# A change to a kernel

A Trainium2 kernel in Tile for eight cores. Each change is traced through the code before it is run; then its result is given, and at the end why.

## The inputs

From the reference program:

~~~python
kernel_name = 'mk_macaron_d1_jaxref_r2_d80416'
_drawn_inputs = setup_float32
def setup_float32(seed: int=0):
    np.random.seed(seed)
    _w = jnp.asarray
    def _L0_attn_setup():
        import jax, jax.numpy as jnp
        import numpy as np
        BSZ, T, D, N, R = (2, 1024, 1024, 16, 128)
        key = jax.random.key(0)
        ks = jax.random.split(key, 5)
        x = jax.random.normal(ks[0], (BSZ, T, D), dtype=jnp.float32)
        W_xproj = jax.random.normal(ks[1], (R + 2 * N, D), dtype=jnp.float32) * 0.02
        W_dt = jax.random.normal(ks[2], (D, R), dtype=jnp.float32) * 0.02
        b_dt = jnp.exp(jax.random.uniform(ks[3], (D,), minval=np.log(0.001), maxval=np.log(0.1)).astype(jnp.float32))
        A_log = jax.random.normal(ks[4], (D, N), dtype=jnp.float32) * 0.01
        D_param = jnp.ones((D,), dtype=jnp.float32)
        return {'x': x, 'W_xproj': W_xproj, 'W_dt': W_dt, 'b_dt': b_dt, 'A_log': A_log, 'D_param': D_param}
    _L0_attn_in = _L0_attn_setup()
    def _L0_ffn_setup():
        import jax, jax.numpy as jnp
        import numpy as np
        TOPK = 4
        key = jax.random.key(0)
        k_x, k_a, k_b, k_w, k_bias = jax.random.split(key, 5)
        b, s, h, j, a, r = (4, 1024, 1024, 1024, 64, 16)
        x = jax.random.normal(k_x, (b, s, h), dtype=jnp.float32)
        A = jax.random.normal(k_a, (a, r, h), dtype=jnp.float32) * 0.02
        B = jax.random.normal(k_b, (a, j, r), dtype=jnp.float32) * 0.02
        W = jax.random.normal(k_w, (j, h), dtype=jnp.float32) * 0.02
        bias = jax.random.normal(k_bias, (j,), dtype=jnp.float32) * 0.02
        return {'x': x, 'A': A, 'B': B, 'W': W, 'bias': bias}
    _L0_ffn_in = _L0_ffn_setup()
    _d = {'L0_attn_x': _L0_attn_in['x'], 'L0_attn_W_xproj': _L0_attn_in['W_xproj'], 'L0_attn_W_dt': _L0_attn_in['W_dt'], 'L0_attn_b_dt': _L0_attn_in['b_dt'], 'L0_attn_A_log': _L0_attn_in['A_log'], 'L0_attn_D_param': _L0_attn_in['D_param'], 'L0_ffn_A': _L0_ffn_in['A'], 'L0_ffn_B': _L0_ffn_in['B'], 'L0_ffn_W': _L0_ffn_in['W'], 'L0_ffn_bias': _L0_ffn_in['bias']}
    _x0 = _d['L0_attn_x']
    _d['L0_attn_x'] = jax.random.normal(jax.random.fold_in(jax.random.key(0), 1), (2, 2048, 1024), dtype=_x0.dtype)
    del _x0
    return _d
def setup_float32(seed=0):
    import zlib
    import numpy as np
    out = dict(_drawn_inputs(seed))
    spreads = {'L0_attn_D_param': (1.0, 0.2)}
    factors = {'L0_attn_b_dt': 5.578, 'L0_attn_A_log': 8.0, 'L0_ffn_A': 3.11, 'L0_ffn_bias': 3.66}
    for name, (base, spread) in spreads.items():
        noise = np.random.default_rng([zlib.crc32(name.encode()), seed]).standard_normal(out[name].shape)
        drawn = base * np.exp(spread * noise) if base else spread * noise
        out[name] = jnp.asarray(drawn.astype(out[name].dtype))
    for name, factor in factors.items():
        out[name] = (out[name] * factor).astype(out[name].dtype)
    return out
def setup_inputs():
    return {k: jnp.asarray(v).astype(jnp.bfloat16) for k, v in setup_float32(0).items()}
~~~

## The kernel

This version passes the check below. Parts that the changes do not touch are left out, as marked.

~~~python
import heapq
from concourse import bass, mybir
BF = mybir.dt.bfloat16
F32 = mybir.dt.float32
ACT = mybir.ActivationFunctionType
ALU = mybir.AluOpType
AX = mybir.AxisListType
P = 128
D = 1024
KB = D // P
T = 2048
NS = 16
NE = 64
NR = 16
NCORE = 8
CH = 512
NCH = T // CH
TI = CH // NCORE
PAY = 3 * TI
GROUPS = [list(range(8))]
def input_shard_spec():
    quarter = ("core_a", "core_b")
    whole = ("core_a", "core_b", "hbm")
    return {
        "L0_attn_W_dt": (quarter, None),
        "L0_attn_b_dt": (quarter,),
        "L0_attn_A_log": (quarter, None),
        "L0_attn_D_param": (quarter,),
        "L0_ffn_A": (whole, None, None),
        "L0_ffn_W": (whole, None),
        "L0_ffn_B": (None, whole, None),
    }
class Planner:
    LAT = 0.2
    SCALE = {"PE": 1.2}
    def __init__(self, slots):
        self.free = dict(slots)
        self.ops = []
        self.last_w = {}
        self.readers = {}
        self.users = {}
    def op(self, eng, cost, prio, fn, r=(), w=(), alloc=(), lat=0.0):
        i = len(self.ops)
        deps = set()
        for k in r:
            if k in self.last_w:
                deps.add(self.last_w[k])
        for k in w:
            if k in self.last_w:
                deps.add(self.last_w[k])
            deps.update(self.readers.get(k, ()))
        for k in r:
            self.readers.setdefault(k, []).append(i)
        for k in w:
            self.last_w[k] = i
            self.readers[k] = []
        for k in set(r) | set(w):
            self.users.setdefault(k, set()).add(i)
        deps.discard(i)
        engs = dict(zip(eng, cost)) if isinstance(eng, tuple) else {eng: cost}
        self.ops.append((engs, prio, fn, deps, list(alloc), lat, set(r) | set(w), isinstance(eng, tuple)))
    def run(self):
        ops, n = self.ops, len(self.ops)
        succ = [[] for _ in range(n)]
        need = [len(o[3]) for o in ops]
        for i, o in enumerate(ops):
            for d in o[3]:
                succ[d].append(i)
        pool_of = {k: p for o in ops for p, k in o[4]}
        left = {k: len(u) for k, u in self.users.items()}
        done_at = {}
        ran_on = {}
        waiting = {}
        def enlist(i):
            for e in ops[i][0]:
                waiting.setdefault(e, []).append(i)
        for i in range(n):
            if need[i] == 0:
                enlist(i)
        busy = {}
        events = [0.0]
        order = []
        ends = []
        t = 0.0
        eps = 1e-6
        while True:
            while ends and ends[0][0] <= t + eps:
                _, i = heapq.heappop(ends)
                for k in ops[i][6]:
                    left[k] -= 1
                    if left[k] == 0 and k in pool_of:
                        self.free[pool_of[k]] += 1
            for eng in list(waiting):
                while eng == "NET" or busy.get(eng, 0.0) <= t + eps:
                    best = None
                    for i in waiting[eng]:
                        o = ops[i]
                        if len(o[0]) > 1 and eng != "POOL" and busy.get("POOL", 0.0) < t + 0.6:
                            continue
                        if len(o[0]) > 1 and eng != "POOL" and sum(len(ops[j][0]) > 1 for j in waiting["POOL"]) < 3:
                            continue
                        if any(done_at[d] + (0.0 if ran_on[d] == eng != "NET" else self.LAT) > t + eps for d in o[3]):
                            continue
                        if any(self.free[p] <= 0 for p, _ in o[4]):
                            continue
                        if best is None or (o[1], i) < (ops[best][1], best):
                            best = i
                    if best is None:
                        break
                    o = ops[best]
                    for e in o[0]:
                        waiting[e].remove(best)
                    for p, _ in o[4]:
                        self.free[p] -= 1
                    end = t + o[0][eng] * self.SCALE.get(eng, 1.0)
                    busy[eng] = end
                    ran_on[best] = eng
                    done_at[best] = end + o[5]
                    order.append((best, (eng,) if o[7] else ()))
                    heapq.heappush(ends, (end + o[5], best))
                    for x in (end, end + o[5], end + o[5] + self.LAT):
                        heapq.heappush(events, x)
                    for j in succ[best]:
                        need[j] -= 1
                        if need[j] == 0:
                            enlist(j)
            if len(order) == n:
                break
            while events and events[0] <= t + eps:
                heapq.heappop(events)
            if not events:
                stuck = sorted({(i, ops[i][1]) for e in waiting for i in waiting[e]})
                raise RuntimeError(f"plan is stuck: {stuck[:20]} {self.free}")
            t = events[0]
        self.length = t
        return order
def kernel(tc, ins, outs):
    nc = tc.nc
    out = outs[0]
    x = ins["L0_attn_x"]
    pid = nc.sync.partition_id()
    with (
        tc.tile_pool(name="const", bufs=1) as const,
        tc.tile_pool(name="dram", bufs=2, space=bass.MemoryType.DRAM) as dram,
        tc.tile_pool(name="pffn", bufs=2, space=bass.MemoryType.PSUM) as pffn,
        tc.tile_pool(name="pbu", bufs=2, space=bass.MemoryType.PSUM) as pbu,
        tc.tile_pool(name="py", bufs=2, space=bass.MemoryType.PSUM) as py,
        tc.tile_pool(name="xres", bufs=2) as xres,
        tc.tile_pool(name="ffn", bufs=2) as ffn,
        tc.tile_pool(name="x1p", bufs=4) as x1p,
        tc.tile_pool(name="exch", bufs=2) as exch,
        tc.tile_pool(name="scan", bufs=2) as scan,
    ):
        def load_x(c):
            xt = xres.tile([P, D], BF, name="xin")
            for b in range(2):
                nc.sync.dma_start(
                    out=xt[b * TI:(b + 1) * TI, :],
                    in_=x[b, bass.ds(c * CH + pid * TI, TI), :],
                )
            return xt
        AT = const.tile([P, NCORE, KB, P], BF, name="AT")
        WT = const.tile([P, NCORE, KB, P], BF, name="WT")
        BT = const.tile([P, NCORE, KB, P], BF, name="BT")
        WxT = const.tile([P, KB, 160], BF, name="WxT")
        WdtT = const.tile([P, 2, P], BF, name="WdtT")
        ident = const.tile([P, P], BF, name="ident")
        ident2 = const.tile([P, P], BF, name="ident2")
        bias0 = const.tile([P, D], BF, name="bias0")
        row0 = const.tile([P, P], BF, name="row0")
        Aneg = const.tile([P, 2, NS], F32, name="Aneg")
        bdt = const.tile([P, 2], F32, name="bdt")
        diagD = const.tile([P, 2, P], BF, name="diagD")
        mhalf = const.tile([P, 1], F32, name="mhalf")
        dAs = [const.tile([P, 4, CH], F32, name=f"dA{i}") for i in range(2)]
        def stage():
            t = scan.tile([P, NCORE, 4, TI], BF, name="Cbc", bufs=4)
            return t[:].rearrange("p R n i -> p (R n i)")
        AW, Braw, own01, own2x = stage(), stage(), stage(), stage()
        zeros = stage()[:, 0:512]
        nc.vector.memset(zeros, 0.0)
        Araw, Wraw = AW[:, 0:D], AW[:, D:2 * D]
        owns = [t.rearrange("p (k m) -> p k m", m=P) for t in (own01[:, 0:D], own01[:, D:2 * D], own2x[:, 0:D])]
        Wx0 = own2x[:, D:2 * D]
        nc.sync.dma_start(out=Araw, in_=ins["L0_ffn_A"].rearrange("a r h -> (a r) h"))
        nc.sync.dma_start(out=Wraw, in_=ins["L0_ffn_W"][:, :])
        xin = {0: load_x(0)}
        Bf = ins["L0_ffn_B"].rearrange("a j r -> a (j r)")
        nc.sync.dma_start(out=Braw[0:NE, :], in_=Bf)
        nc.sync.dma_start(out=Braw[NE:P, 0:P * NR - 1], in_=Bf[:, 1:])
        nc.vector.memset(bias0[:], 0.0)
        Wx1 = const.tile([32, D], BF, name="Wx1")
        Wd = const.tile([P, 2, P], BF, name="Wd")
        small = const.tile([P, 2, NS + 2], BF, name="small")
# ... lines 195 to 199 left out
        nc.sync.dma_start(out=small[:, :, NS + 1], in_=ins["L0_attn_D_param"].rearrange("(c p) -> p c", p=P))
        nc.sync.dma_start(out=bias0[0:1, :], in_=ins["L0_ffn_bias"][None, :])
        xin[1] = load_x(1)
        nc.gpsimd.memset(ident[:], 1.0)
        nc.gpsimd.affine_select(
            out=ident[:], in_=ident[:], pattern=[[1, P]], compare_op=ALU.is_equal,
            fill=0.0, base=0, channel_multiplier=-1,
        )
        nc.gpsimd.tensor_scalar_mul(ident2[:], ident[:], 2.0)
        nc.gpsimd.memset(mhalf[:], -0.5)
        nc.vector.memset(row0[:], 0.0)
        nc.vector.memset(row0[0:1, :], 1.0)
        for t in dAs:
            nc.gpsimd.memset(t[:, :, 0:1], 0.0)
        env = {}
        slots = {"acc": 2, "pbu": 2, "yp": 2, "h": 4, "hc": 4, "Cbc": 4, "diagB": 3, "U": 3, "xin": 2,
                 "x1": 4, "ffn": 2, "xn": 1, "xT": 1, "sq": 1, "vsb": 1, "mvec": 1, "rv": 1, "rvT": 1, "x2": 1,
                 "x3": 1, "pay": 1, "bcs": 1, "delta": 2, "dx": 1, "dxT": 2, "ypay": 2, "st": 2, "ev": 2}
        pl = Planner(slots)
        add = pl.op
        V, A, E, G, N = "DVE", "ACT", "PE", "POOL", "NET"
        def tile(key, pool, shape, dt, name, **kw):
            env[key] = pool.tile(shape, dt, name=name, **kw)
            return env[key]
        def tpn(fast):
            return "pbu" if fast else "acc"
        def tp_tile(key, fast, shape, dt=BF):
            return tile(key, pbu if fast else pffn, shape, dt, "bu" if fast else "acc")
        def transposes(u, ktp, ksrc, get, prio, fast, w=()):
            def go(ks):
                if ks[0] == 0:
                    t = tile(ktp, pbu, [P, 2, KB, P], BF, "bu") if fast else tile(ktp, pffn, [P, KB, P], BF, "acc")
                    env["half", ktp] = [t[:, 0, 0:4], t[:, 1, 0:4]] if fast else [t[:, 0:4], t[:, 4:]]
                for k in ks:
                    nc.tensor.transpose(env["half", ktp][k // 4][:, k % 4, :], get(k), ident[:])
            if fast:
                add(E, 0.25, prio, lambda: go((0, 1, 2, 3)), r=[ksrc, (ksrc, 0)], w=[ktp, (ktp, 0)], alloc=[("pbu", ktp)])
                add(E, 0.25, prio, lambda: go((4, 5, 6, 7)), r=[ksrc, (ksrc, 1), ktp], w=[(ktp, 1), *w])
            else:
                add(E, 0.5, prio, lambda: go(range(KB)), r=[ksrc], w=[ktp, (ktp, 0), (ktp, 1), *w], alloc=[("acc", ktp)])
        def layernorm(u, src, prio, fast, seq=(), tfast=None):
            seq = list(seq)
            tfast = fast if tfast is None else tfast
            kx, kst, ktp = ("xn", u), ("lnst", u), ("lntp", u)
            def small(key):
                tile(("mv", u), ffn, [P, 2], F32, "mvar", bufs=3)
                tile(("rstd", u), ffn, [P, 1], F32, "rstd", bufs=3)
                tile(("nm", u), ffn, [P, 1], F32, "nm", bufs=3)
            if fast:
                def stats(s):
                    if s == 0:
                        small(u)
                        env["st", u] = ffn.tile([P, 2, 6], F32, name="st")
                    st = env["st", u]
                    nc.vector.bn_stats(st[:, s, :], env[src][:, s * 512:(s + 1) * 512])
                    if s == 1:
                        nc.vector.bn_aggr(env["mv", u][:], st[:])
                        nc.vector.tensor_scalar_add(env["rstd", u][:], env["mv", u][:, 1:2], 1e-5)
                add(V, 0.6, prio, lambda: stats(0), r=[(src, 0)] + seq, w=[kst])
                add(V, 0.9, prio, lambda: stats(1), r=[src, (src, 1)], w=[kst])
            else:
                def s1():
                    small(u)
                    tile(kx, ffn, [P, D], BF, "xn", bufs=1)
                    nc.scalar.activation(env[kx][:], env[src][:], ACT.Copy, accum_out=env["mv", u][:, 0:1])
                add(A, 1.04, prio, s1, r=[src] + seq, w=[kst, kx], alloc=[("xn", kx)])
                add(V, 0.07, prio, lambda: nc.vector.tensor_scalar_mul(env["nm", u][:], env["mv", u][:, 0:1], -1.0 / D),
                    w=[kst])
                add(A, 1.13, prio, lambda: nc.scalar.activation(
                    env[kx][:], env[src][:], ACT.Square, bias=env["nm", u][:], accum_out=env["mv", u][:, 1:2]),
                    r=[src], w=[kst, kx])
                def s2():
                    nc.vector.tensor_scalar(env["rstd", u][:], env["mv", u][:, 1:2], 1.0 / D, 1e-5, ALU.mult, ALU.add)
                    nc.vector.tensor_scalar_mul(env["mv", u][:, 0:1], env["mv", u][:, 0:1], 1.0 / D)
                add(V, 0.14, prio, s2, w=[kst])
            add(G, 0.51, prio - 2, lambda: nc.gpsimd.tensor_tensor(env["rstd", u][:], env["rstd", u][:], mhalf[:], ALU.pow),
                w=[kst])
            def norm():
                if fast:
                    tile(kx, ffn, [P, D], BF, "xn", bufs=1)
                nc.vector.tensor_scalar(env[kx][:], env[src][:], env["mv", u][:, 0:1], env["rstd", u][:],
                                        ALU.subtract, ALU.mult)
            add(V, 0.46, prio, norm, r=[src, kst], w=[kx], alloc=[("xn", kx)] if fast else [])
            transposes(u, ktp, kx, lambda k: env[kx][:, k * P:(k + 1) * P], prio, tfast)
            return ktp
        def copy_halves(key, dkey, mk, prio, fast, post=()):
            if fast:
                def go_a():
                    mk()
                    nc.scalar.copy(env[dkey][:, 0:4], env["half", key][0])
                add(A, 0.48, prio, go_a, r=[(key, 0), key], w=[dkey, (dkey, 0)], alloc=list(post))
                add(V, 0.33, prio, lambda: nc.vector.tensor_copy(env[dkey][:, 4:], env["half", key][1]),
                    r=[(key, 1), key, dkey], w=[(dkey, 1)])
            else:
                def go():
                    mk()
                    nc.scalar.copy(env[dkey][:], env[key][:])
                add(A, 0.9, prio, go, r=[(key, 0), (key, 1), key], w=[dkey, (dkey, 0), (dkey, 1)], alloc=list(post))
        def ffn_ops(u, src, dst, mkdst, dalloc, prio, dp, fast, after=()):
            step = [prio]
            def nx():
                step[0] += dp
                return step[0]
            ktp = layernorm((u, 0), src, prio, fast or u == ("f", 1), ["ffnseq", *after], fast)
            kxT = ("xT", u)
            copy_halves(ktp, kxT, lambda: tile(kxT, ffn, [P, KB, P], BF, "xT", bufs=1), nx(), fast, [("xT", kxT)])
# ... lines 306 to 310 left out
                def vec(k0, s=s, kv=kv):
                    if k0 == 0:
                        tile(kv, pffn, [P, 512], F32, "acc")
                    for k in range(k0, k0 + 4):
                        rhs = AT[:, :, k, s * 64:(s + 1) * 64].rearrange("p R (r a) -> p r R a", r=8)
                        nc.tensor.matmul(env[kv][:], env[kxT][:, k, :], rhs, start=(k == 0), stop=(k == KB - 1))
# ... lines 317 to 319 left out
                def sqf(s=s, kv=kv, hr=hr):
                    if s == 0:
                        tile(ksq, ffn, [P, NR, NE], F32, "sq", bufs=1)
                        tile(kvs, ffn, [P, NR, NE], BF, "vsb", bufs=1)
                    nc.scalar.activation(env[ksq][:, hr].rearrange("p r a -> p (r a)"), env[kv][:], ACT.Square)
                    if not fast:
                        nc.scalar.copy(env[kvs][:, hr].rearrange("p r a -> p (r a)"), env[kv][:])
# ... lines 327 to 333 left out
            def n2f(h):
                if h == 0:
                    tile(km, ffn, [P, NE], BF, "mask")
                    env["n2", u] = ffn.tile([P, 2, NE], F32, name="n2")
                nc.vector.tensor_reduce(env["n2", u][:, h], env[ksq][:, 8 * h:8 * h + 8].rearrange("p r a -> p a r"),
                                        AX.X, ALU.add)
            def maskf():
                n2 = env["n2", u][:, 0]
                nc.vector.tensor_tensor(n2, n2, env["n2", u][:, 1], ALU.add)
                m8 = ffn.tile([P, 8], F32, name="m8")
                nc.vector.max(m8[:], n2)
                nc.vector.tensor_scalar(env[km][:], n2, m8[:, 3:4], 0.25, ALU.is_ge, ALU.mult)
            def vsum(rs):
                if rs.start == 0:
                    env["mvec", u] = ffn.tile([P, NR, NE], BF, name="mvec", bufs=1)
                    tile(kv_, ffn, [P, NR], F32, "v")
                n = rs.stop - rs.start
                nc.vector.tensor_tensor(env["mvec", u][:, rs], env[kvs][:, rs],
                                        env[km][:].unsqueeze(1).to_broadcast([P, n, NE]), ALU.mult)
                nc.vector.tensor_reduce(env[kv_][:, rs], env["mvec", u][:, rs], AX.X, ALU.add)
            def rvf(e, rs):
                if rs.start == 0:
                    tile(krv, ffn, [P, NR, NE], BF, "rv", bufs=1)
                n = rs.stop - rs.start
                (nc.vector if e == V else nc.gpsimd).tensor_tensor(
                    env[krv][:, rs], env[km][:].unsqueeze(1).to_broadcast([P, n, NE]),
                    env[kv_][:, rs].unsqueeze(2).to_broadcast([P, n, NE]), ALU.mult)
# ... lines 361 to 374 left out
            def base_ops(s):
                def base(k0):
                    sl = slice(s * 512, (s + 1) * 512)
                    if k0 == 0:
# ... lines 379 to 382 left out
                        else:
                            env[kacc[s]] = pffn.tile([P, 512], F32, name="acc")[:]
# ... lines 385 to 404 left out
            copy_halves(ktp2, krT, lambda: tile(krT, ffn, [P, KB, P], BF, "rvT", bufs=1), step[0], fast, [("rvT", krT)])
# ... lines 406 to 409 left out
                def up(k0, s=s):
                    for k in range(k0, k0 + 4):
                        nc.tensor.matmul(env[kacc[s]], env[krT][:, k, :], BT[:, 4 * s:4 * s + 4, k, :], start=False,
                                         stop=(k == KB - 1))
                for k0 in (0, 4):
                    add(E, 0.9, step[0], lambda k0=k0, up=up: up(k0), r=[krT, (krT, k0 // 4), "BT"], w=[kacc[s]] + ([("wt", u)] if fast else []))
                def out_half(s=s):
                    sl = slice(s * 512, (s + 1) * 512)
                    if s == 0:
                        mkdst()
                    if fast and s:
                        nc.vector.tensor_scalar_mul(env[dst][:, sl], env[kacc[s]], 0.5)
                    else:
                        nc.scalar.mul(env[dst][:, sl], env[kacc[s]], 0.5)
# ... lines 424 to 427 left out
        def first(c, prio, dp, fast=False, after=()):
            kin, kx1 = ("xin", c), ("x1", c)
            if c >= 2:
                def ld():
                    env[kin] = load_x(c)
# ... lines 433 to 438 left out
            p += dp
            def pay(b):
                if b == 0:
                    tile(kpay, exch, [P, 4, 2, PAY], BF, "pay", bufs=1)
                for bb in range(2):
                    q = slice(2 * b, 2 * b + 2)
                    (nc.vector.tensor_copy if fast and b else nc.scalar.copy)(
                        env[kpay][:, q, bb, 0:2 * TI].rearrange("p q (c i) -> p q c i", c=2),
                        env["half", ktp][b][:, :, bb * TI:(bb + 1) * TI].rearrange("p (q c) i -> p q c i", c=2))
# ... lines 448 to 450 left out
            def proj(j):
                if j == 0:
                    pz = tile(kpz, pbu, [P, 2, 512], F32, "bu") if fast else tile(kpz, pffn, [P, 2, P], F32, "acc")
                    env["z", c] = [pz[:, h, 0:P] for h in range(2)]
                off = 32 * j
                for k in range(KB):
                    q, cc = divmod(k, 2)
                    nc.tensor.matmul(env["z", c][j], WxT[:, k, off:off + P], env[kpay][:, q, :, cc * TI:(cc + 1) * TI],
                                     start=(k == 0), stop=(k == KB - 1))
# ... lines 460 to 462 left out
            def rest(j):
                zz = env["z", c][j].rearrange("p (b i) -> p b i", b=2)
                if j == 0:
                    nc.scalar.copy(env[kpay][:, :, :, 2 * TI:], zz.unsqueeze(1).to_broadcast([P, 4, 2, TI]))
                else:
                    tile(kb, exch, [P, 4, 2, TI], BF, "bcs", bufs=1)
                    (nc.vector.tensor_copy if fast else nc.scalar.copy)(
                        env[kb][96:128], zz[96:128].unsqueeze(1).to_broadcast([32, 4, 2, TI]))
            add(A, 0.48, p, lambda: rest(0), r=[kpz, (kpz, 0)], w=[kpay])
            add(V if fast else A, 0.48, p, lambda: rest(1), r=[kpz, (kpz, 1)], w=[kb], alloc=[("bcs", kb)])
            def send():
                U = tile(kU, exch, [P, NCORE, PAY], BF, "U", bufs=3)
                bcd = tile(("bcd", c), dram, [NCORE, 32, TI], BF, "bcd", bufs=NCH)
                with tc.collective(replica_groups=GROUPS, shared_outs=[U[:], bcd[:]], sems=2, stream=f"x{c}") as cc:
                    n1 = cc.remote_dma_broadcast_einops(
                        bcd[:], env[kb][96:128].rearrange("p q b f -> p (q b) f"), remote_sem=cc.sems[1],
                        rearrange="R p S f -> S R p f")
                    n0 = cc.remote_dma_broadcast_einops(
                        U[:], env[kpay][:].rearrange("p q b f -> p (q b) f"), remote_sem=cc.sems[0],
                        rearrange="R p S f -> S p R f")
                    cc.wait_inc(cc.sems[0], n0, acquire=[U[:]])
                    cc.wait_inc(cc.sems[1], n1, acquire=[bcd[:]])
# ... lines 485 to 490 left out
            def ldB():
                BTt = tile(kBT, scan, [NS, NCORE, TI], BF, "BTt")
                nc.sync.dma_start(out=BTt[:], in_=env["bcd", c][:, 0:NS, :].rearrange("R n i -> n R i"))
            add(N, 0, p, ldB, r=[("bcd", c)], w=[kBT], lat=2.2)
            def dproj(ch):
                if ch == 0:
                    tile(kpz, pbu, [P, 2, CH], F32, "bu")
                nc.tensor.matmul(env[kpz][:, ch, :], WdtT[:, ch, :], env[kU][:, :, 2 * TI:], start=True, stop=True)
# ... lines 499 to 501 left out
            def sp(chs):
                if chs[0] == 0:
                    tile(kd, scan, [P, 2, CH], F32, "delta")
                for ch in chs:
                    nc.scalar.activation(env[kd][:, ch, :], env[kpz][:, ch, :], ACT.Softplus, bias=bdt[:, ch:ch + 1])
# ... lines 507 to 515 left out
                def dec():
                    d = tile(kdd, scan, [P, 2, NS], F32, "dec")
                    for ch in range(2):
                        nc.scalar.activation(d[:, ch, :], Aneg[:, ch, :], ACT.Exp, scale=env[kd][:, ch, 0:1])
                    tile(("inc", c), scan, [P, 2, NS], BF, "inc")
                add(A, 0.4, p, dec, r=[kd], w=[kdd])
            kb, kBt = ("tpb", c), ("Bt", c)
            def trB():
                t = tp_tile(kb, fast, [P, 4, NS])
                f = env[kBT][:].rearrange("n R i -> n (R i)")
                for tb in range(4):
                    nc.tensor.transpose(t[:, tb, :], f[:, tb * P:(tb + 1) * P], ident[0:NS, 0:NS])
            add(E, 0.1, p, trB, r=[kBT], w=[kb], alloc=[(tpn(fast), kb)])
            def cpB():
                tile(kBt, scan, [P, 4, NS], BF, "Bt")
                (nc.vector.tensor_copy if fast else nc.scalar.copy)(env[kBt][:], env[kb][:])
            add(V if fast else A, 0.1, p, cpB, r=[kb], w=[kBt])
            ktd, kdT = ("tdx", c), ("dxT", c)
            def mul(e, ch):
                if ch == 0:
                    tile(kdx, scan, [P, 2, CH], BF, "dx", bufs=1)
                (nc.vector if e == V else nc.gpsimd).tensor_tensor(
                    env[kdx][:, ch, :].rearrange("p (R i) -> p R i", R=NCORE),
                    env[kd][:, ch, :].rearrange("p (R i) -> p R i", R=NCORE),
                    env[kU][:, :, ch * TI:(ch + 1) * TI], ALU.mult)
            def trD(ch):
                if ch == 0:
                    t = tile(ktd, pbu, [P, 2, 8, P], BF, "bu") if fast else tile(ktd, pffn, [P, 2, 4, P], BF, "acc")
                    env["dh", c] = [t[:, 0, 0:4], t[:, 1, 0:4]]
                for tb in range(4):
                    nc.tensor.transpose(env["dh", c][ch][:, tb, :], env[kdx][:, ch, tb * P:(tb + 1) * P], ident[:])
            def cpD(ch):
                if ch == 0:
                    tile(kdT, scan, [P, 2, 4, P], BF, "dxT")
                (nc.vector.tensor_copy if fast else nc.scalar.copy)(env[kdT][:, ch], env["dh", c][ch])
# ... lines 551 to 563 left out
            def ldC():
                Cbc = tile(kC, scan, [P, NCORE, 4, TI], BF, "Cbc", bufs=4)
                nc.sync.dma_start(
                    out=Cbc[:].rearrange("p R n i -> p R (n i)"),
                    in_=env["bcd", c][:, NS + n0:NS + n0 + 4, :].rearrange("R n i -> R (n i)").unsqueeze(0)
                    .to_broadcast([P, NCORE, 4 * TI]))
            add("CDMA", 1.6, p, ldC, r=[("bcd", c)], w=[kC], alloc=[("Cbc", kC)], lat=2.2)
            def dg(tb):
                if tb == 0:
                    tile(kD, scan, [P, 4, 4, P], BF, "diagB", bufs=3)
                nc.gpsimd.affine_select(
                    out=env[kD][:, tb], in_=env["Bt", c][:, tb, n0:n0 + 4].unsqueeze(2).to_broadcast([P, 4, P]),
                    pattern=[[0, 4], [1, P]], compare_op=ALU.is_equal, fill=0.0, base=0, channel_multiplier=-1)
# ... lines 577 to 607 left out
                        def exps(ch=ch, n0=n0, dA=dA):
                            for j in range(2):
                                nc.scalar.activation(dA[:, j, 1:], env[kd][:, ch, 1:], ACT.Exp,
                                                     scale=Aneg[:, ch, n0 + j:n0 + j + 1])
                        add(A, 1.23, p, exps, r=[kd, (kd, ch), "Aneg"], w=[kA])
                        def bu(ch=ch, n0=n0, kbu=kbu, kD=kD):
                            t = tile(kbu, pbu, [P, 2, CH], F32, "bu")
                            for j in range(2):
                                for tb in range(4):
                                    nc.tensor.matmul(t[:, j, tb * P:(tb + 1) * P], env[kdT][:, ch, tb, :],
                                                     env[kD][:, tb, (n0 + j) % 4, :], start=True, stop=(tb > 0 or c == 0))
                                    if tb == 0 and c > 0:
                                        nc.tensor.matmul(t[:, j, 0:1], ident[:], env["inc", c][:, ch, n0 + j:n0 + j + 1],
                                                         start=False, stop=True)
                        add(E, 0.6, p - 3 * dp, bu, r=[kdT, (kdT, ch), kD] + ([("inc", c, ch, g)] if c else []), w=[kbu, "buseq"], alloc=[("pbu", kbu)])
                        def sc(dA=dA, kbu=kbu, kh=kh, khc=khc):
                            tile(khc, scan, [P, 2, CH], BF, "hc", bufs=4)
                            h = tile(kh, scan, [P, 2, CH], BF, "h", bufs=4)
                            nc.vector.tensor_tensor_scan(
                                h[:].rearrange("p j t -> p (j t)"), dA.rearrange("p j t -> p (j t)"),
                                env[kbu][:].rearrange("p j t -> p (j t)"), 0.0, ALU.mult, ALU.add)
                        add(V, 2.2, p, sc, r=[kA, kbu], w=[kh, khc], alloc=[("h", kh), ("hc", khc)])
                        if c + 1 < NCH:
                            def keep(ch=ch, n0=n0, kh=kh):
                                if ch == 0 and n0 == 0:
                                    tile(kst, scan, [P, 2, NS], F32, "hstate")
                                nc.scalar.copy(env[kst][:, ch, n0:n0 + 2], env[kh][:, :, CH - 1])
# ... lines 635 to 637 left out
                        def cm(e, j, n0=n0, kh=kh, khc=khc, kC=kC):
                            (nc.vector if e == V else nc.gpsimd).tensor_tensor(
                                env[khc][:, j, :].rearrange("p (R i) -> p R i", R=NCORE),
                                env[kh][:, j, :].rearrange("p (R i) -> p R i", R=NCORE),
                                env[kC][:, :, (n0 + j) % 4, :], ALU.mult)
# ... lines 643 to 646 left out
                        def ysum(n0=n0, khc=khc, ky=ky, ch=ch):
                            if n0 == 0:
                                tile(ky, py, [P, CH], F32, "yp")
                                nc.tensor.matmul(env[ky][:], diagD[:, ch, :], env["U", c][:, :, ch * TI:(ch + 1) * TI],
                                                 start=True, stop=False)
                            for j in range(2):
                                nc.tensor.matmul(env[ky][:], ident[:], env[khc][:, j, :], start=False, stop=(n0 + j == NS - 1))
# ... lines 654 to 658 left out
                def yev(ky=ky, kyp=kyp, ch=ch):
                    tile(kyp, exch, [P, NCORE, TI], BF, f"ypay{ch}", bufs=1)
                    nc.scalar.copy(env[kyp][:], env[ky][:].rearrange("p (S i) -> p S i", S=NCORE))
                add(A, 0.48, p, yev, r=[ky], w=[kyp, ("yslot", ch)])
                def ysend(kyp=kyp, ch=ch):
                    yr = tile(("yr", c, ch), exch, [P, NCORE, TI], BF, f"yr{ch}")
                    with tc.collective(replica_groups=GROUPS, shared_outs=[yr[:]], sems=1, stream=f"y{c}{ch}") as cc:
                        ni = cc.remote_dma_broadcast_einops(yr[:], env[kyp][:], remote_sem=cc.sems[0],
                                                            rearrange="R p S f -> S p R f")
                        cc.wait_inc(cc.sems[0], ni, acquire=[yr[:]])
                add(N, 0, p, ysend, r=[kyp, ("yslot", ch)], w=[("yr", c, ch)], lat=2.8)
        def second(c, p, dp, fast=False, after=()):
            kx2, kx3 = ("x2", c), ("x3", c)
            ka = [("yacc", c, s) for s in range(2)]
            for s in range(2):
                def ya(s=s):
                    acc = tile(ka[s], pffn, [P, 512], F32, "acc")
                    nc.tensor.matmul(acc[:], ident[:], env["x1", c][:, s * 512:(s + 1) * 512], start=True, stop=False)
                    for k in range(4):
                        kk = s * 4 + k
                        nc.tensor.matmul(acc[:, k * P:(k + 1) * P],
                                         env["yr", c, kk % 2][:].rearrange("p (q b) i -> p q (b i)", b=2)[:, kk // 2],
                                         ident[:], start=False, stop=(k == 3))
                add(E, 0.45, p, ya, r=[("x1", c), ("yr", c, 0), ("yr", c, 1), *after], w=[ka[s]], alloc=[("acc", ka[s])])
                def ev(s=s):
                    if s == 0:
                        tile(kx2, ffn, [P, D], BF, "x2", bufs=1)
                    sl = slice(s * 512, (s + 1) * 512)
                    (nc.vector.tensor_copy if fast and s else nc.scalar.copy)(env[kx2][:, sl], env[ka[s]][:])
                add(V if fast and s else A, 0.5, p, ev, r=[ka[s]], w=[kx2, (kx2, s)], alloc=[] if s else [("x2", kx2)])
            if fast:
                warm(6, [ka[1]], [], 2, p)
            p = ffn_ops(("s", c), kx2, kx3, lambda: tile(kx3, ffn, [P, D], BF, "x3", bufs=1), [("x3", kx3)], p + dp, dp, fast, after)
            for s in range(2):
                kev = ("ev", c, s)
                def gather(s=s, kev=kev):
                    sl = slice(s * 512, (s + 1) * 512)
                    ev = tile(kev, exch, [P, NCORE, 512], BF, "ev", bufs=2)[:]
                    with tc.collective(replica_groups=GROUPS, shared_outs=[ev], sems=1, stream=f"o{c}{s}") as cc:
                        n0 = cc.remote_dma_broadcast_einops(ev, env[kx3][:, sl], remote_sem=cc.sems[0],
                                                            repeat="R p f -> S p R f")
                        cc.wait_inc(cc.sems[0], n0, acquire=[ev])
                    for b in range(2):
                        for h in range(2):
                            (nc.scalar if fast and b else nc.sync).dma_start(
                                out=out[b, c * CH:(c + 1) * CH, sl].rearrange("(R i) d -> i R d", R=NCORE)[:, 4 * h:4 * h + 4],
                                in_=ev[b * TI:(b + 1) * TI, 4 * h:4 * h + 4])
                add("ODMA", 6.2, p, gather, r=[(kx3, s)], w=[kev], alloc=[("ev", kev)], lat=3.0)
        def weights():
            for i, (raw, key) in enumerate(((Araw, "AT"), (Wraw, "WT"), (Braw, "BT"))):
                kr, kt, ko = ("raw", i), ("wtp", i), ("own", i)
                add(N, 0, -900, lambda: None, w=[kr], lat=4.0 + 0.8 * i)
                dst = (AT, WT, BT)[i]
                if i < 2:
                    def tr(i=i, raw=raw, kt=kt):
                        t = tile(kt, pbu, [P, KB, P], BF, "bu")
                        for h in range(KB):
                            nc.tensor.transpose(t[:, h, :], raw[:, h * P:(h + 1) * P], ident[:])
                    add(E, 0.86, -900 + i, tr, r=[kr], w=[kt], alloc=[("pbu", kt)])
                    def ev(h, i=i, kt=kt):
                        fn = nc.vector.tensor_copy if h else nc.scalar.copy
                        hs = slice(4 * h, 4 * h + 4)
                        if i == 0:
                            fn(owns[0][:, hs].rearrange("p k (r a) -> p k r a", r=NR),
                               env[kt][:, hs].rearrange("p k (a r) -> p k r a", r=NR))
                        else:
                            fn(owns[1][:, hs], env[kt][:, hs])
                    for h in range(2):
                        add(V if h else A, 0.5, -900 + i, lambda h=h, ev=ev: ev(h), r=[kt], w=[(ko, h), (*ko, h)])
                else:
                    add(V, 1.13, -890, lambda: nc.vector.tensor_copy(
                        owns[2], Braw.rearrange("p (j k e) -> p k j e", k=KB, e=2)[:, :, :, 0]),
                        r=[kr, ("own", 1, 0), ("own", 1, 1)], w=[(ko, 0), (ko, 1)])
                def send(i=i, dst=dst):
                    with tc.collective(replica_groups=GROUPS, shared_outs=[dst[:]], sems=1, stream=f"w{i}") as cc:
                        n = cc.remote_dma_broadcast_einops(
                            dst[:].rearrange("p R k m -> p R (k m)"), owns[i].rearrange("p k m -> p (k m)"),
                            remote_sem=cc.sems[0], repeat="R p f -> S p R f")
                        cc.wait_inc(cc.sems[0], n, acquire=[dst[:]])
                add("WDMA", 5.83, -900 + i, send, r=[(ko, 0), (ko, 1)], w=[key], lat=2.0)
        def smalls(p):
            add(N, 0, p, lambda: None, w=["wx"], lat=7.5)
            for h0 in range(0, KB, 4):
                k = ("wxtp", h0)
                def tr(h0=h0, k=k):
                    t = tile(k, pbu, [P, 4, 160], BF, "bu")
                    for h in range(4):
                        nc.tensor.transpose(t[:, h, 0:P], Wx0[:, (h0 + h) * P:(h0 + h + 1) * P], ident[:])
                        nc.tensor.transpose(t[:, h, P:160], Wx1[:, (h0 + h) * P:(h0 + h + 1) * P], ident[0:32, 0:32])
                add(E, 1.3, p, tr, r=["wx"], w=[k], alloc=[("pbu", k)])
                add(A, 0.6, p, lambda h0=h0, k=k: nc.scalar.copy(WxT[:, h0:h0 + 4, :], env[k][:]), r=[k], w=["WxT"])
            def trd():
                t = tile("wdtp", pbu, [P, 2, P], BF, "bu")
                for c in range(2):
                    nc.tensor.transpose(t[:, c, :], Wd[:, c, :], ident[:])
            add(E, 0.2, p, trd, r=["wx"], w=["wdtp"], alloc=[("pbu", "wdtp")])
            def rest():
                nc.vector.tensor_copy(WdtT[:], env["wdtp"][:])
                nc.vector.tensor_copy(bdt[:], small[:, :, NS])
                for c in range(2):
                    nc.vector.tensor_scalar_mul(diagD[:, c, :], ident[:], small[:, c, NS + 1:NS + 2])
            add(V, 0.6, p, rest, r=["wdtp"], w=["WdtT"])
            def ae():
                env["aexp"] = const.tile([P, 2, NS], F32, name="aexp")
                nc.scalar.activation(env["aexp"][:], small[:, :, 0:NS], ACT.Exp)
            add(A, 0.15, p, ae, r=["wx"], w=["aexp"])
            add(V, 0.1, p, lambda: nc.vector.tensor_scalar_mul(Aneg[:], env["aexp"][:], -1.0), r=["aexp"], w=["Aneg"])
        def warm(n, r, w, tag, prio):
            kt = ("warm", tag)
            def go(i):
                if i == 0:
                    tile(kt, pffn, [P, 512], F32, "acc")
                for _ in range(2):
                    nc.tensor.matmul(env[kt][:], row0[:], zeros, start=True, stop=True)
            for i in range(n):
                add(E, 0.8, prio, lambda i=i: go(i), r=r, w=[kt] + (w if i == n - 1 else []),
                    alloc=[] if i else [("acc", kt)])
        for c in range(2):
            env["xin", c] = xin[c]
        weights()
        smalls(-150)
        add(N, 0, 0, lambda: None, w=["zero"], lat=1.5)
        warm(12, ["zero"], [], 0, -600)
        first(0, -800, 1, fast=True)
        def preload():
            nc.scalar.activation(env["aexp"][:, 0, 0:1], bdt[:, 0:1], ACT.Softplus)
        add(A, 1.4, -750, preload, r=["WdtT", "Aneg", ("pay", 0), (("pay", 0), 0)], w=["aexp"])
        prep(0, -700, 1, fast=True)
        def at(i):
            c, idx = divmod(i, 16)
            return [("h", c, idx // 2 % 2, idx // 4 * 2 + idx % 2)]
        first(1, 1, 0.3, after=[("pay", 0)])
        prep(1, 0, 0.1)
        main(0, 0, 1)
        first(2, 4, 1.5, after=at(4))
        prep(2, 22, 0.1)
        main(1, 16, 1)
        second(0, 18, 1.5, after=at(17))
        first(3, 34, 0.3, after=at(18))
        prep(3, 38, 0.1)
        main(2, 32, 1)
        second(1, 36, 0.3, after=at(39))
        main(3, 48, 1)
        second(2, 48, 1.5)
        warm(4, ["last"], [], 1, 0)
        second(3, 64, 1, fast=True)
        order = pl.run()
        eng = mybir.EngineType
        with tc.manual_schedule(engines={eng.PE, eng.Activation, eng.DVE}):
            for i, e in order:
                fn = pl.ops[i][2]
                fn(*e)
~~~

## The check

Each version is built for the chip and then run in the instruction-level simulator with its race detector on. The run must end, and the outputs must be finite and agree with the reference within bounds. A version can fail by a data race, a semaphore race, a deadlock, NaN or inf, wrong values, a read of memory that it has not written, or a refusal by the build. The simulator fills memory that was never written with NaN and refuses most reads of bytes that still belong to an earlier tile. Tile gives a tile its slot at its first write; tiles of one tag take their slots in the order in which the code first writes them, while other ready work may be reordered; a deadlock over slots is found when the kernel is built.

## Change 1, to the kernel above

~~~diff
--- before.py
+++ after.py
@@ -1,4 +1,3 @@
-import heapq
 from concourse import bass, mybir
 BF = mybir.dt.bfloat16
 F32 = mybir.dt.float32
@@ -30,110 +29,54 @@
         "L0_ffn_W": (whole, None),
         "L0_ffn_B": (None, whole, None),
     }
-class Planner:
-    LAT = 0.2
-    SCALE = {"PE": 1.2}
-    def __init__(self, slots):
-        self.free = dict(slots)
-        self.ops = []
-        self.last_w = {}
-        self.readers = {}
-        self.users = {}
-    def op(self, eng, cost, prio, fn, r=(), w=(), alloc=(), lat=0.0):
-        i = len(self.ops)
-        deps = set()
-        for k in r:
-            if k in self.last_w:
-                deps.add(self.last_w[k])
-        for k in w:
-            if k in self.last_w:
-                deps.add(self.last_w[k])
-            deps.update(self.readers.get(k, ()))
-        for k in r:
-            self.readers.setdefault(k, []).append(i)
-        for k in w:
-            self.last_w[k] = i
-            self.readers[k] = []
-        for k in set(r) | set(w):
-            self.users.setdefault(k, set()).add(i)
-        deps.discard(i)
-        engs = dict(zip(eng, cost)) if isinstance(eng, tuple) else {eng: cost}
-        self.ops.append((engs, prio, fn, deps, list(alloc), lat, set(r) | set(w), isinstance(eng, tuple)))
+ORDER = """
+35 22 5 0 10 305 13 23 24 25 1 6 2 3 4 26 36 7 8 27 20 11 28 21 37 29 38 30 39 31 9 40 41 42 32 43 33 34 44 45 48 46
+12 47 49 52 14 50 51 53 59 15 54 55 60 56 57 61 58 63 62 65 64 101 67 66 68 18 69 19 70 73 71 16 72 74 17 75 76 77 78
+79 80 81 82 83 84 87 102 85 103 104 88 86 202 105 106 169 107 89 90 93 91 94 111 160 174 159 95 161 108 162 92 163 164
+109 195 98 165 112 166 110 167 96 168 113 118 114 170 97 188 171 115 99 172 116 119 181 173 100 117 175 182 176 120
+183 189 207 178g 121 179g 177 122 190 196 186g 184 214 123 185g 126 197 221 193g 208 203 191 180 204 228 209 215 199g
+124 200g 198 187 125 205 216 222 306 212g 127 240 206 128 546 307 211g 219v 210 217 308 229 218g 129 247 309 310 213
+130 192g 311 220 223 312 131 194 201 313 132 241 230 226g 133 314 225g 254 315 134 242 232g 248 261 317 135 233g 316
+318 136 249 273 245g 137 255 244g 319 227 320 138 234 252g 321 139 246 322 243 262 250 251g 280 323 140 141 224 231
+253 143 256 324 326 142 144 325 263 257 259g 287 327 146 145 235 274 258g 328 275 281 266g 264 268 294 329 265g 151
+260 152 282 276 236 406 147 148 332 237 149 238 239 288 285g 284v 330 289 277g 267 150 295 278g 331 333 369 366 283
+296 290 385 153 279 378 156 286 154 368 334 365 371 370 292g 291v 155 367 301 379 399 299g 302 386 380 298g 335 297
+392 269 373 157 336 293 270 372 387 337 300 271 272 158 303 374 393 411 375 338 304 400 394 376 339 390g 381 382g 388
+418 340 412 401 397g 511 395 425 509 341 383g 510 403v 419 404v 432 342 396g 384 402 512 420 343 389g 513 398 405 377
+344 391 407 413 426 345 408 451 346 409 347 422g 348 514 433 427 349 415g 515 350 410 414 421 423g 444 416v 445 516
+434 417 352 351 614 517 428 424 458 429g 430g 518 452 465 446 519 437g 357 435 431 520 436g 358 521 453 477 448g 439
+353 354 447 524 355 440 441 459 455g 522 460 442 438 456g 525 356 359 523 463v 466 610 611 607 606 478 526 362 527 531
+491 443 528 473 529 532 461 530 484 474 475 360 476 363 454 361 462g 467 364 533 464 608 485 469v 468 498 479 470g 534
+547 449g 471 612 492 486 535 481g 472 450 619 457 482g 536 548 480 493 626 489g 499 483 488g 549 537 500 615 494 487
+633 490 616 620 617 505 539 496g 538 550 609 506 502v 640 621 544 551 627 618 501 495g 540 613 552 652 541 623g 628
+553 622 624g 634 554 503g 497 629 659 635 641 630g 647 555 648 504 649 642 653 636 666 637g 556 507 638g 625 557 508
+654 660 644g 643 673 558 645g 639 561 559 655 685 656g 661 667 650 560 542 631g 562 565 662 692 663g 563 564 664g 543
+632 545 566 657g 668 674 567 658 665 675 686 699 671g 568 646 669 670g 569 687 693 706 677g 750 570 751 678g 676 694
+752 688 718 690g 700 571 753 689g 754 573 696g 725 755 697g 574 572 756 651 575 695 757 576 758 759 691 577 701 760
+578 698 707 761 672 579 708 719 704g 580 762 703g 732 763 581 720 711g 739 765 582 702 766 764 710g 583 721 726 709
+768 723g 767 584 722g 679 769 585 705 770 586 712 727 587 588 724 590 733 771 589 730g 728 740 591 729g 772 734 774
+731 593 592 795 773 746 741 735 736g 747 775 824 594 776 737g 595 713 596 598 777 744g 738 743g 778 680 745 599 597
+780 600 742 779 793 791 788 789 790 800 787 792 794 785 603 601 781 602 681 748 682 782 806 749 683 783 684 812 714
+604 715 801 784 716 605 807 802 717 818 907 796 905 786 797 906 798 808 813 908 799 909 803g 829 804g 910 819 814 911
+825 805 826 835 809g 816v 830 912 820 841 913 815g 810g 817 914 847 831 836 822g 915 811 827 916 828 837 842 853 833g
+917 832g 918 843 859 839g 848 834 919 838g 920 849 865 844g 921 821g 840 922 923 854 850g 871 823 924 860 925 851g 926
+927 845g 928 855 929 846 852 861 866 877 856g 930 857g 931 867 872 883 862g 932 863g 933 873 889 868g 878 869g 858 934
+864 940 879 895 874g 884 870 875g 935 885 880g 890 881g 936 891 887g 882 896 886g 937 897 893g 938 892g 888 939 899v
+876 901 898v 941 894 902 900 942 903 904 943 944 945 946 948 947 950 956 949 951 957 952 958 953 959 954 960 961 962
+955 963 964 965 968 966 972 969 967 979 970 973 974 980 971 975 981 976 977 982 978 983 985 984 986 987 988 989 990
+993 991 992 994
+"""
+class Recorder:
+    def __init__(self):
+        self.steps = []
+    def op(self, eng, cost, prio, fn, **_):
+        self.steps.append(fn)
     def run(self):
-        ops, n = self.ops, len(self.ops)
-        succ = [[] for _ in range(n)]
-        need = [len(o[3]) for o in ops]
-        for i, o in enumerate(ops):
-            for d in o[3]:
-                succ[d].append(i)
-        pool_of = {k: p for o in ops for p, k in o[4]}
-        left = {k: len(u) for k, u in self.users.items()}
-        done_at = {}
-        ran_on = {}
-        waiting = {}
-        def enlist(i):
-            for e in ops[i][0]:
-                waiting.setdefault(e, []).append(i)
-        for i in range(n):
-            if need[i] == 0:
-                enlist(i)
-        busy = {}
-        events = [0.0]
-        order = []
-        ends = []
-        t = 0.0
-        eps = 1e-6
-        while True:
-            while ends and ends[0][0] <= t + eps:
-                _, i = heapq.heappop(ends)
-                for k in ops[i][6]:
-                    left[k] -= 1
-                    if left[k] == 0 and k in pool_of:
-                        self.free[pool_of[k]] += 1
-            for eng in list(waiting):
-                while eng == "NET" or busy.get(eng, 0.0) <= t + eps:
-                    best = None
-                    for i in waiting[eng]:
-                        o = ops[i]
-                        if len(o[0]) > 1 and eng != "POOL" and busy.get("POOL", 0.0) < t + 0.6:
-                            continue
-                        if len(o[0]) > 1 and eng != "POOL" and sum(len(ops[j][0]) > 1 for j in waiting["POOL"]) < 3:
-                            continue
-                        if any(done_at[d] + (0.0 if ran_on[d] == eng != "NET" else self.LAT) > t + eps for d in o[3]):
-                            continue
-                        if any(self.free[p] <= 0 for p, _ in o[4]):
-                            continue
-                        if best is None or (o[1], i) < (ops[best][1], best):
-                            best = i
-                    if best is None:
-                        break
-                    o = ops[best]
-                    for e in o[0]:
-                        waiting[e].remove(best)
-                    for p, _ in o[4]:
-                        self.free[p] -= 1
-                    end = t + o[0][eng] * self.SCALE.get(eng, 1.0)
-                    busy[eng] = end
-                    ran_on[best] = eng
-                    done_at[best] = end + o[5]
-                    order.append((best, (eng,) if o[7] else ()))
-                    heapq.heappush(ends, (end + o[5], best))
-                    for x in (end, end + o[5], end + o[5] + self.LAT):
-                        heapq.heappush(events, x)
-                    for j in succ[best]:
-                        need[j] -= 1
-                        if need[j] == 0:
-                            enlist(j)
-            if len(order) == n:
-                break
-            while events and events[0] <= t + eps:
-                heapq.heappop(events)
-            if not events:
-                stuck = sorted({(i, ops[i][1]) for e in waiting for i in waiting[e]})
-                raise RuntimeError(f"plan is stuck: {stuck[:20]} {self.free}")
-            t = events[0]
-        self.length = t
-        return order
+        for token in ORDER.split():
+            if token[-1] in "vg":
+                yield self.steps[int(token[:-1])], ("DVE" if token[-1] == "v" else "POOL",)
+            else:
+                yield self.steps[int(token)], ()
 def kernel(tc, ins, outs):
     nc = tc.nc
     out = outs[0]
@@ -177,8 +120,8 @@
             t = scan.tile([P, NCORE, 4, TI], BF, name="Cbc", bufs=4)
             return t[:].rearrange("p R n i -> p (R n i)")
         AW, Braw, own01, own2x = stage(), stage(), stage(), stage()
-        zeros = stage()[:, 0:512]
-        nc.vector.memset(zeros, 0.0)
+        zeros = const.tile([P, 512], BF, name="zeros")
+        nc.vector.memset(zeros[:], 0.0)
         Araw, Wraw = AW[:, 0:D], AW[:, D:2 * D]
         owns = [t.rearrange("p (k m) -> p k m", m=P) for t in (own01[:, 0:D], own01[:, D:2 * D], own2x[:, 0:D])]
         Wx0 = own2x[:, D:2 * D]
@@ -212,10 +155,7 @@
         for t in dAs:
             nc.gpsimd.memset(t[:, :, 0:1], 0.0)
         env = {}
-        slots = {"acc": 2, "pbu": 2, "yp": 2, "h": 4, "hc": 4, "Cbc": 4, "diagB": 3, "U": 3, "xin": 2,
-                 "x1": 4, "ffn": 2, "xn": 1, "xT": 1, "sq": 1, "vsb": 1, "mvec": 1, "rv": 1, "rvT": 1, "x2": 1,
-                 "x3": 1, "pay": 1, "bcs": 1, "delta": 2, "dx": 1, "dxT": 2, "ypay": 2, "st": 2, "ev": 2}
-        pl = Planner(slots)
+        pl = Recorder()
         add = pl.op
         V, A, E, G, N = "DVE", "ACT", "PE", "POOL", "NET"
         def tile(key, pool, shape, dt, name, **kw):
@@ -769,7 +709,7 @@
                 if i == 0:
                     tile(kt, pffn, [P, 512], F32, "acc")
                 for _ in range(2):
-                    nc.tensor.matmul(env[kt][:], row0[:], zeros, start=True, stop=True)
+                    nc.tensor.matmul(env[kt][:], row0[:], zeros[:], start=True, stop=True)
             for i in range(n):
                 add(E, 0.8, prio, lambda i=i: go(i), r=r, w=[kt] + (w if i == n - 1 else []),
                     alloc=[] if i else [("acc", kt)])
@@ -802,9 +742,7 @@
         second(2, 48, 1.5)
         warm(4, ["last"], [], 1, 0)
         second(3, 64, 1, fast=True)
-        order = pl.run()
         eng = mybir.EngineType
         with tc.manual_schedule(engines={eng.PE, eng.Activation, eng.DVE}):
-            for i, e in order:
-                fn = pl.ops[i][2]
-                fn(*e)
+            for fn, on in pl.run():
+                fn(*on)
~~~

### Trace

1. The diff, hunk by hunk.
   - `import heapq` goes.
   - `Planner` is replaced by a literal `ORDER` and a `Recorder`. `op` keeps only `fn`, and `run` yields the function plus `("DVE",)` or `("POOL",)` for the suffixes `v` and `g`.
   - `zeros` moves from a fifth `Cbc` tile of the scan pool to `const.tile([P, 512], BF)`, with its memset on `zeros[:]`.
   - `slots` and `pl = Planner(slots)` become `pl = Recorder()`.
   - `warm` uses `zeros[:]` as the moving operand.
   - The final loop calls `fn(*on)` over the generator.
   - No semaphore, collective, DMA or PSUM tag is edited. What changes is the order in which code is emitted, and the slots available to `Cbc`.

2. `Recorder.op(self, eng, cost, prio, fn, **_)`. The printed `add` calls pass four positional arguments and give `r`, `w`, `alloc` and `lat` by keyword, so the signature accepts them. Step numbers are the call order, as in `Planner.op`. For the suffixes, `V` is "DVE" and the functions compare `e == V`, so `v` selects `nc.vector` and `g` selects `nc.gpsimd`.

3. Do the literal numbers match the call order?
   - `weights` gives 0-4, 5-9 and 10-12.
   - `smalls` gives 13 (wait), 14-17 (Wx), 18 (`trd`), 19 (`rest`), 20 (`ae`) and 21 (`Aneg`).
   - "zero" is 22, the twelve warm steps are 23-34, and `first(0)` starts at 35.
   - In `ORDER`, 20 precedes 21 and 18 precedes 19. 1 and 6 precede 2, 3, 7 and 8, and 23 (which creates the warm tile) precedes 24-34. Then come 35, 36, 37, 38, 39, 40, which are stats, pow, norm and transposes in producer order.

4. The main groups. In chunk 0 the suffixes sit at 178, 179, 185, 186, 192, 193, 199 and 200, then 211, 212. This gives a load of C at 169, four `dg` at 170-173, and then seven steps per channel and pair: exps 174, bu 175, sc 176, keep 177, cm 178 and 179, ysum 180. The group period is 33, with loads at 169, 202, 235 and 268. In chunk 1 the loads are 373, 406, 439 and 472, with cm at 382/383, 389/390, 396/397 and 403/404. Chunk 3 has no keep, and its cm pairs 803/804, 809/810 and 815/816 have period 6. The numbering therefore fits the printed loops, and the suffixes fall on the two-engine steps. Some of the code that adds steps is left out (`main`, `first`, `prep`), so the count cannot be formed in full.

5. Does the literal order respect producers? For the first trip, 170-173 precede 175, 175 precedes 176, 176 precedes 177-179, and both cm steps precede 180. The run `117 175 182 176 120 183 189 207 178g 121 179g` shows this. For a middle trip, 223 (sc) precedes 225 and 226, and 194 (ysum) follows `192g` and `193g`. In the tail, 897 precedes 898v and 899v, and the final steps rise almost monotonically.

6. The `dAs` buffers. 174, 195, 188 and 181 (four exps) are all emitted before 176, the first scan. Can they overwrite one another? There are two tiles of `[P, 4, CH]`, and each step uses two of the four rows, so there is room for four steps. The choice of `dA` is left out. The fifth, 207, comes after 176; 214 comes after 183, 221 after 190 and 228 after 197. That spacing matches four areas used in turn, and column 0 of all of them is memset. Emission does not put a new exp in front of the scan that should read the old contents.

7. PSUM tag `bu` has two slots, each with two banks (`[P, 2, 512]` F32 is 4 KiB). 175 and 182 take both, and 189 comes after 176, the reader that frees the first. 196 comes after 183, and 208 after 190. PE therefore never waits for a scan that can only follow it. The `start=True` in each 128-column piece clears written-bits over its bank. The printed loop completes each piece before the next opens, and `inc` lands in piece 0 directly after that piece's first matmul. The rewrite leaves that sequence inside a single step.

8. Tags `h` and `hc`, four slots each. Scan 223 is the seventh, so it needs a slot that an earlier tile has left, such as that of the third (190). Its h readers are 191, `192g` and `193g`, all emitted earlier. Its hc reader, ysum 194, is emitted after 223 (`220 223 312 131 194`). Is that a cycle? `tile(khc, ...)` only declares the tile, and hc is first written by cm 225/226, which appear after 194. A slot is taken at first write, so the scan does not wait on 194. Ysum 201 also stands ahead of the next cm: `194 201 ... 226g` emits it first. Closed.

9. Early x loads. 305 is the start of `first(2)`, whose `ld` makes a third `xin` tile while two slots hold chunks 0 and 1. Its DMA waits for the readers of chunk 0. The SP queue is not among `engines={eng.PE, eng.Activation, eng.DVE}`, so other ready DMAs may go ahead. Nothing needed to release chunk 0 reads chunk 2.

10. `Cbc` tag: bufs is 4. The staged tiles are now AW, Braw, own2x (first touched through `Wx0`; its write is left out) and own01, which is four in all. Before, zeros was a fifth tile, read by the late `warm` steps, so it held a slot throughout. Now all four are released after weight transposes, copies and sends. Step 202 is emitted before 169, and for their slots both wait for the weights' readers, which do not depend on them. The loads for groups 2 and 3 follow, and 406 reuses a slot after the cm readers of a first-chunk group. Slot pressure falls by one.

11. `zeros` itself: 512 bf16 is 1 KiB per partition, in a bufs=1 pool with a distinct name. `nc.vector.memset(zeros[:], 0.0)` writes all of it before any warm step. The matmul operands are bf16 `row0` and `zeros[:]`, and the output of 512 fp32 is one bank, the limit that the Trainium skill's PSUM page states. Any further use of `zeros` in left-out lines is not visible. The space total cannot be formed, and 1 KiB is small growth.

12. Could the missing planner remove a needed ordering? `LAT`, `free` and `deps` only shaped emission, and the steps made of `lambda: None` add no instructions. Tile derives waits from the tile accesses, and collectives keep their own `wait_inc` with `acquire`. The stale-read risk would be a consumer emitted before its producer. The trips above show none, and an absent tile would raise a key error at build.

13. Weighing: the riskiest new access is the one in step 8, a scan emitted ahead of the ysum that frees an hc slot. It is closed because hc is first written by cm, which comes after 194 and 201. What remains is an unverified stretch of the thousand-token list, chiefly tags whose steps are left out. No certain fault was found, so the forecast is that the check passes.

Verdict before the run: it passes the check (chance of passing: 83 in 100).

### Result

The version passed the check.

## Why change 1 passed

A near version deadlocked:

~~~text
concourse.bass_interp.DeadlockException: Deadlock detected!
Tile Cbc_2442 (needed by I-2443, InstDMACopy from kernel.py::506) is waiting for a slot of tag 'Cbc' (without tag= or offset=, a tile's tag is its name) of pool 'scan' (bufs=4); all of that tag's slots are held by Cbc_144, Cbc_2384, Cbc_2412, Cbc_2420.
Tile ev_3181 (needed by I-3183, InstRemoteDMABroadcastHostgenTriggerAnt from kernel.py::637) is waiting for a slot of tag 'ev' (without tag= or offset=, a tile's tag is its name) of pool 'exch' (bufs=2); all of that tag's slots are held by ev_2908, ev_3005.
If the tiles on a line above must be live at the same time, raise bufs= for their tag or give some of them another tag.
[cut]
~~~

From that version to this one:

~~~diff
--- before.py
+++ after.py
@@ -121,6 +121,6 @@
             return t[:].rearrange("p R n i -> p (R n i)")
         AW, Braw, own01, own2x = stage(), stage(), stage(), stage()
-        zeros = stage()[:, 0:512]
-        nc.vector.memset(zeros, 0.0)
+        zeros = const.tile([P, 512], BF, name="zeros")
+        nc.vector.memset(zeros[:], 0.0)
         Araw, Wraw = AW[:, 0:D], AW[:, D:2 * D]
         owns = [t.rearrange("p (k m) -> p k m", m=P) for t in (own01[:, 0:D], own01[:, D:2 * D], own2x[:, 0:D])]
@@ -710,5 +710,5 @@
                     tile(kt, pffn, [P, 512], F32, "acc")
                 for _ in range(2):
-                    nc.tensor.matmul(env[kt][:], row0[:], zeros, start=True, stop=True)
+                    nc.tensor.matmul(env[kt][:], row0[:], zeros[:], start=True, stop=True)
             for i in range(n):
                 add(E, 0.8, prio, lambda i=i: go(i), r=r, w=[kt] + (w if i == n - 1 else []),
~~~

The place most likely to break is tag `Cbc`, which has `bufs=4`. Counting calls gives the chunk-3 C loads as steps 680, 713, 795 and 824. `ORDER` emits them as 795, 824, 713, 680, so the first group's load is emitted last. That inference uses the printed period of the `cm` steps, because `main` and the code around `ldC` are partly left out.

Rule (code and message): a tile that is still to be read keeps its slot, and the tag has four. In the near version `zeros = stage()[:, 0:512]` was a `Cbc` tile, still read by `warm(6, [ka[1]], [], 2, p)` inside `second(3, 64, 1, fast=True)`. That warm waits for chunk 3's output.

The message fits. `Cbc_144` is likely `zeros`; `Cbc_2384`, `Cbc_2412` and `Cbc_2420` are likely 795, 824 and 713; `Cbc_2442` is likely 680. The first group's `cm` steps likely need 680. One of them, `816v`, stands in DVE's order ahead of scan 820 and of every later group's scan, so DVE stops there and no later group frees a C tile. The `ev_3181` line is likely a consequence.

`zeros = const.tile([P, 512], BF, name="zeros")` gives the loads all four slots. The original kernel also staged `zeros` in `Cbc`. What kept it safe was the order `Planner.run` computed, which is not printed.

On a chip. No chip run of this version is shown, and a pass in the simulator leaves that open.

The trace in hindsight. The forecast was right. Step 10 met the deciding line: the old `zeros` "held a slot throughout", and "Slot pressure falls by one". It never tested chunk 3's loads, emitted 795, 824, 713, 680, and step 13 ranked the `hc` slot first instead.

Step 3 is false in "Then come 35": 35 is the first token of `ORDER`, and 36 to 40 stand among the warm steps 24-34.

Step 5 is false in offering "170-173 precede 175" as producer order. Bu 208 is emitted before 203, and 274 before 236, so the diagonals run ahead: 160-163 likely feed 175, and 170-173 a later group. Step 10's "The loads for groups 2 and 3 follow" rests on the same reading: after 202 and 169 the list emits 159 and 164, likely the loads of chunk 0's first two groups.

Steps 4, 6 and 9 lean on left-out lines. The pass settles the doubts of steps 8, 9 and 13 for the simulator.

To carry over. When a computed issue order is frozen into a literal list, list the first writes of each multi-slot tag in that order, and check that no long-lived tile of the tag leaves too few slots for a load that is issued last but needed first.
